# A change to a kernel

A Trainium2 kernel in raw Bass. Each change is traced through the code before it is run; then its result is given, and at the end why.

## The inputs

From the reference program:

~~~python
kernel_name = 'mk_decoder_preln_d1_seqx_r8_393b5d'
~~~

The reference program's inputs, by name, type and shape:

~~~text
x: float32 [16, 128, 256]
ctx_512: float32 [16, 128, 64]
L0_attn_Wq: float32 [256, 2048]
L0_attn_Wk: float32 [256, 512]
L0_attn_Wv: float32 [256, 512]
L0_attn_Wo: float32 [2048, 256]
L0_attn_lam: float32 [16]
L0_xattn_Wq: float32 [2048, 256]
L0_xattn_w_kc_q: float32 [16, 128, 192]
L0_xattn_w_kc_kv: float32 [16, 128, 64]
L0_xattn_W_qr: float32 [16, 192, 64]
L0_xattn_W_kr: float32 [16, 64, 64]
L0_xattn_Wo: float32 [256, 2048]
L0_ffn_gate_w: float32 [16, 256]
L0_ffn_w1: float32 [16, 352, 256]
L0_ffn_w2: float32 [16, 256, 176]
L0_ffn_shared_w1: float32 [704, 256]
L0_ffn_shared_w2: float32 [256, 352]
~~~

## The kernel

This version passes the check below. Parts that the changes do not touch are left out, as marked.

~~~python
import concourse.bass as bass
from concourse import mybir
from contextlib import ExitStack
B, S, DM = 16, 128, 256
KT = DM // 128
CB = 4
NC = B // CB
CW = CB * S
H, HG = 16, 4
NG = H // HG
UN = B
WINDOW = 64
# ... lines 13 to 15 left out
XQ, XC = 192, 64
XT = HG * XQ // 128
XP = HG // 2
E, EI, SI, TOPK = 16, 176, 352, 6
IT = (E * EI + 384) // 128
TG = 5
CG = IT // TG
KC = 64
RB_WQ, RB_KCQ = 0, HG * DM
RB_QR = RB_KCQ + HG * XQ
RB_KR = RB_QR + XP * 2 * 2 * XQ
# ... lines 27 to 33 stand in the diff
    if isinstance(value, int) and value <= 0:
        return
    eng.wait_ge(sem, value)
def decoder_kernel(nc, x, ctx_in, in_wqk, in_wv, in_wo, in_lam, in_taba, in_rawb, in_tabb, in_kvtab,
                   in_rawc, in_gate, ident, mask, out):
    f32, f32r, bf16 = mybir.dt.float32, mybir.dt.float32r, mybir.dt.bfloat16
    ALU, ACT, AX = mybir.AluOpType, mybir.ActivationFunctionType, mybir.AxisListType
    ctx = ExitStack()
    def sem(name):
        return ctx.enter_context(nc.semaphore(name))
    def sb(stack, name, shape, dt=f32):
        return stack.enter_context(nc.sbuf_tensor(name, shape, dt))
    with ctx:
        x_sb = sb(ctx, "x_sb", [128, B, DM])
        xnf = sb(ctx, "xnf", [128, KT, B * S])
# ... lines 49 to 54 left out
        rstd = sb(ctx, "rstd", [128, B])
        mhalf = sb(ctx, "mhalf", [128, B])
        idf = sb(ctx, "idf", [128, 128])
# ... lines 58 to 64 stand in the diff
        ratio = sb(ctx, "ratio", [128, 2, 4])
        rho = sb(ctx, "rho", [128, 2, 4])
        rsum = sb(ctx, "rsum", [128, 2, 4])
# ... lines 68 to 94 left out
        kvtab = sb(bm, "kvtab", [128, 2, XC])
# ... lines 96 to 98 left out
        qr = sb(bm, "qr", [128, 2, XP, CW])
        kvr = sb(bm, "kvr", [128, B, 2, XC])
        eb = sb(bm, "eb", [128, 2, HG, S])
        ob = sb(bm, "ob", [128, 2, XP, S])
# ... lines 103 to 120 stand in the diff
        g8 = sb(cm, "g8", [128, B, 8])
        ggt = sb(cm, "ggt", [128, B, E])
        geq = sb(cm, "geq", [128, B, E])
        gcum = sb(cm, "gcum", [128, B, E])
        gone = sb(cm, "gone", [128, B, E])
        gr1 = sb(cm, "gr1", [128, B, E])
        gr2 = sb(cm, "gr2", [128, B, E])
        gmx = sb(cm, "gmx", [128, B])
        gsum = sb(cm, "gsum", [128, B])
# ... lines 130 to 135 stand in the diff
            return ps[:, n, :]
        def quads(ap):
            return ap.rearrange("p (h k) -> p h k", k=S)
        s_x = [sem(f"x_loaded{c}") for c in range(NC)]
        s_const, s_mask, s_cst = sem("identity_loaded"), sem("mask_loaded"), sem("const_ready")
        ln_st, ln_ag, ln_var = sem("ln_stats"), sem("ln_aggr"), sem("ln_var")
        ln_rs, ln_xt = sem("ln_rstd"), sem("ln_token_major")
        ln_tp, ln_f = sem("ln_transposed"), sem("ln_feature_major")
        ln_h, ln_l, ln_l2 = sem("ln_high"), sem("ln_low_first_tile"), sem("ln_low_second_tile")
        a_raw, a_tab = sem("a_raw_loaded"), sem("a_tables_loaded")
        a_wvl, a_wld = sem("a_wv_loaded"), sem("a_weights_loaded")
# ... lines 147 to 153 left out
        a_o, a_wo, a_y, a_nl = sem("a_o_ready"), sem("a_out"), sem("a_x_added"), sem("a_nlam_ready")
        b_raw_s, b_ctx = sem("b_raw_loaded"), sem("b_ctx_loaded")
        b_kv, b_kz = sem("b_kv_step"), sem("b_kv_zeroed")
        b_kvp, b_kvc = sem("b_kv_transposed"), sem("b_kv_block")
        b_it, b_if, b_m = sem("b_item_done"), sem("b_item_taken"), sem("b_high_and_m_ready")
        b_qr, b_qs = sem("b_qr"), sem("b_qr_ready")
        b_sc, b_mx, b_ex = sem("b_scores"), sem("b_negmax"), sem("b_exp")
        b_rs, b_dn = sem("b_rsum"), sem("b_weights_normed")
        b_tp, b_pt, b_pv = sem("b_transposed"), sem("b_pt_ready"), sem("b_pv")
        b_o, b_wo, b_y = sem("b_o_ready"), sem("b_out"), sem("b_x_added")
        c_raw_s = sem("c_raw_loaded")
# ... lines 165 to 171 stand in the diff
        s_out, s_cst2, c_gws = sem("out_stored"), sem("mhalf_ready"), sem("c_gate_weights_loaded")
        block = ctx.enter_context(nc.Block())
        A_ITEMS = ["k", "k'", "q0", "q1", "q2", "q3", "v"]
        AN, AV = len(A_ITEMS), A_ITEMS.index("v")
        A_SLOT = {(0, 0): 0, (0, 1): 1, (1, 0): 2, (1, 1): 3, (2, 0): 4, (2, 1): 5, (3, 0): 6}
        AW = AN - 1
        A_EXTRA = {("first", 3, 1): [("ln", 3, 0)], ("first", 3, 2): [("ln", 3, 1)],
# ... lines 179 to 184 left out
                   ("drain", 1, 0): [("ln", 6, 0)], ("drain", 1, 1): [("ln", 6, 1)], ("drain", 1, 2): [("qb", 0)],
                   ("drain", 2, 0): [("qb", 1)], ("drain", 2, 2): [("qb", 2), ("qb", 3)]}
        def a_part(first, final, drain):
            return "first" if first else "final" if final else "drain" if drain else ""
        A_START, A_TURNS = [[0, 1, 2, 3], [4, 5, 6]], 4
        def bcast(tab):
# ... lines 191 to 214 stand in the diff
        A_S, B_S = [ps[:, 0:2, :], ps[:, 2:4, :]], [ps[:, 0, :], ps[:, 1, :]]
        PTB, OB, YB, PJ, QRB = 4, 5, 6, 7, 7
        C_G, C_U, C_C = [2, 3], [4, 5], [6, 7]
        def ln_bank(c, kt):
# ... lines 219 to 228 stand in the diff
                if c == 0:
                    sp.dma_start(idf[:, :], ident).then_inc(s_const, 16)
                sp.dma_start(x_sb[:, CB * c:CB * (c + 1), :],
                             x[CB * c:CB * (c + 1)].rearrange("b p d -> p b d")).then_inc(s_x[c], 16)
                if c == 0:
                    sp.dma_start(raw_a[:, :, :], in_wqk[0]).then_inc(a_raw, 16)
                if c == 1:
                    sp.dma_start(taba[:, :, :], in_taba).then_inc(a_tab, 16)
                    sp.dma_start(maskf[:, :], mask).then_inc(s_mask, 16)
            sp.dma_start(wv[:, :, :], in_wv).then_inc(a_wvl, 16)
            sp.dma_start(nlam[:, :], in_lam).then_inc(a_wld, 16)
            sp.dma_start(wo[:, :, :], in_wo).then_inc(a_wld, 16)
            sp.dma_start(raw_b[:, :], in_rawb[0]).then_inc(b_raw_s, 16)
            with sp.Fori(0, NG - 1) as g:
                sp.wait_ge(a_lo, g * AW + AW)
                sp.dma_start(raw_a[:, :, :], in_wqk[bass.ds(g + 1, 1)].rearrange("o p k n -> p (o k) n"))\
                  .then_inc(a_raw, 16)
            sp.wait_ge(a_pf, NG * NC * AN)
            sp.wait_ge(a_k, NG * NC)
# ... lines 248 to 260 stand in the diff
                  .then_inc(c_raw_s, 16)
            for c in range(NC):
                sp.wait_ge(c_y, (CG - 1) * NC + c + 1)
                sp.dma_start(out[CB * c:CB * (c + 1)].rearrange("b p d -> p b d"),
                             x_sb[:, CB * c:CB * (c + 1), :]).then_inc(s_out, 16)
            sp.wait_ge(c_raw_s, 16 * (CG + 1))
            sp.wait_ge(s_out, 16 * NC)
        @block.tensor
        def _(pe):
            def three_pass(out_ap, wh, wl, c):
                tok = slice(CW * c, CW * (c + 1))
                steps = [(w(kt), m[:, kt, tok]) for kt in range(KT) for w, m in ((wh, xnh), (wh, xnl), (wl, xnh))]
# ... lines 273 to 275 left out
            def ln_turn(m, kt, bk):
                pe.wait_ge(ln_xt, m + 1)
                for j in range(CB):
                    last = pe.transpose(quads(bank(bk))[:, j, :], xnt[:, m % 2, j, 128 * kt:128 * (kt + 1)], idf[:, :])
                last.then_inc(ln_tp, 1)
            def ln_ready(m):
                pe.wait_ge(ln_l, m + 1)
                pe.wait_ge(ln_l2, m + 1)
            def layer_norm(stage):
                for c in range(NC):
                    for kt in range(KT):
                        if c >= 2:
                            pe.wait_ge(ln_h, 2 * (stage * NC + c - 2) + kt + 1)
                        ln_turn(stage * NC + c, kt, ln_bank(c, kt))
# ... lines 290 to 406 left out
            def b_do(g_to, c, what, n):
# ... lines 408 to 426 left out
                bk = bank(2 + n_par(n))
# ... lines 428 to 443 left out
            place = [0]
            def prep_of(g_to, t):
                if isinstance(g_to, int) and g_to == 0:
# ... lines 447 to 455 stand in the diff
                        if u:
                            pe.wait_ge(ln_h, 2 * (2 * NC - 1) + 1)
# ... lines 458 to 471 stand in the diff
                    if j == 0:
                        pe.wait_ge(b_qs, (g * NC + (c + 1)) * XP)
                    wait(pe, b_ex, n - 1)
# ... lines 475 to 479 left out
                if two:
                    pe.wait_ge(b_dn, n - 1)
# ... lines 482 to 494 left out
                if not (first and u < 3):
                    if u == 3:
                        pe.wait_ge(b_if, b_item(g, 2, 2, ("wco", 1)) + 1)
                    pe.wait_ge(b_o, n - 2)
                    wait(pe, b_y, n - 3)
                    for p in range(XP):
                        last = pe.matmul(ps[:, YB, 0:DM], ob[:, (u - 3) % 2, p, :], wco[:, p, :],
# ... lines 502 to 507 stand in the diff
                    ln_turn(c, kt, ln_bank(c, kt))
                if c == 0:
                    ln_ready(0)
# ... lines 511 to 527 left out
            item = XT + 4
            for what in B_FIRST[item:]:
                b_do(0, 0, what, item - 1 if what[0] == "qr" else item)
                item += what[0] != "qr"
# ... lines 532 to 560 stand in the diff
                    wait(pe, c_y, g * NC + c)
                par = (TG * c + t) % 2
# ... lines 563 to 569 left out
            def c_unit(g, c, t, first=False):
                k = TG * c + t
                v = g * (NC * TG) + k
# ... lines 573 to 578 stand in the diff
                wait(pe, c_hu, v - 1)
# ... lines 580 to 586 stand in the diff
                for t in range(TG):
                    c_unit(0, c, t, first=True)
# ... lines 589 to 594 left out
        def _(dve):
            def ln_stats(m):
                c = m % NC
                if m < NC:
                    dve.wait_ge(s_x[c], 16)
                else:
                    dve.wait_ge((a_y, b_y)[m // NC - 1], (NG - 1) * UN + CB * (c + 1))
                seqs = range(CB * c, CB * (c + 1))
                for b in seqs:
                    last = dve.bn_stats(stats[:, b, :], x_sb[:, b, :])
                last.then_inc(ln_st, 1)
                dve.wait_ge(ln_st, m + 1)
                for b in seqs:
                    last = dve.bn_aggr(mv[:, b, :], stats[:, b, :])
                last.then_inc(ln_ag, 1)
                dve.wait_ge(ln_ag, m + 1)
                dve.tensor_scalar(veps[:, CB * c:CB * (c + 1)], mv[:, CB * c:CB * (c + 1), 1], LN_EPS, None,
                                  ALU.add).then_inc(ln_var, 1)
            def ln_norm(m):
                c = m % NC
                dve.wait_ge(ln_rs, m + 1)
                wait(dve, ln_tp, 2 * (m - 2) + 2)
                for j in range(CB):
                    b = CB * c + j
                    last = dve.tensor_scalar(xnt[:, c % 2, j, :], x_sb[:, b, :], mv[:, b, 0:1], rstd[:, b:b + 1],
                                             ALU.subtract, ALU.mult)
                last.then_inc(ln_xt, 1)
            def ln_low(m):
                tok = slice(CW * (m % NC), CW * (m % NC + 1))
                dve.wait_ge(ln_h, 2 * m + 1)
                dve.tensor_tensor(xnl[:, 0, tok], xnf[:, 0, tok], xnh[:, 0, tok].bitcast(f32),
                                  ALU.subtract).then_inc(ln_l, 1)
            def layer_norm(stage):
                first = stage * NC
                for m in range(first, first + NC):
                    ln_stats(m)
                for m in range(first, first + NC):
                    ln_norm(m)
                    if m > first:
                        ln_low(m - 1)
                ln_low(first + NC - 1)
# ... lines 636 to 703 left out
                def slot(s, between):
                    if not drain and (j, s) in A_SLOT and not (final and c == NC - 1):
                        a_take(g + 1 if c == NC - 1 else g, (c + 1) % NC, A_SLOT[j, s], between)
                    else:
                        between()
                    for what in A_EXTRA.get((a_part(first, final, drain), u, s), []):
                        if what[0] == "prep":
                            b_take(what, what[1], None, what[1], bank(PJ))
                        if what[0] == "qb":
                            b_take(what, BF // 2 + what[1], (BF // 2 + what[1]) % 2, None)
# ... lines 714 to 747 left out
            def b_take(what, n, par, m_done, bk=None):
                kind, t = what
                if kind == "qr":
                    return
                if bk is None:
                    bk = bank(2 + par)
# ... lines 754 to 758 left out
                elif kind == "prep":
                    dve.wait_ge(b_m, m_done + 1)
                    last = dve.tensor_tensor(wbl[:, t, :, :].rearrange("p k n -> p (k n)"), bk[:, 0:256],
                                             wbh[:, t, :, :].rearrange("p k n -> p (k n)").bitcast(f32), ALU.subtract)
# ... lines 763 to 776 stand in the diff
                    wait(dve, b_ex, n - 1)
                    dve.tensor_reduce(negmax[:, u % 2, 0:HG], quads(B_S[u % 2]), axis=AX.X, op=ALU.max,
                                      negate=True).then_inc(b_mx, 1)
                if not (first and u < 1) and not (drain and u >= 1):
                    par = (u - 1) % 2
                    dve.wait_ge(b_ex, n)
                    wait(dve, b_dn, n - 2)
                    dve.reciprocal(rsum[:, par, :], sums[:, par, 0:HG]).then_inc(b_rs, 1)
                slot(1)
# ... lines 786 to 793 stand in the diff
            ln_low(0)
            dve.wait_ge(a_tab, 16)
# ... lines 796 to 798 left out
            dve.tensor_copy(idb[:, :], idf[:, :]).then_inc(s_cst, 1)
# ... lines 800 to 820 left out
            item = XT + 4
            for what in B_FIRST[item:]:
                b_take(what, item, item % 2, what[1])
                item += what[0] != "qr"
# ... lines 825 to 877 stand in the diff
                    dst = x_sb[:, CB * c + 2 * i:CB * c + 2 * i + 2, :].rearrange("p b d -> p (b d)")
                    last = dve.tensor_tensor(dst, bank(i), dst, ALU.add)
                last.then_inc(c_y, 1)
            def c_unit(g, c, t, first=False):
                k = TG * c + t
                v, par = g * (NC * TG) + k, k % 2
                dve.wait_ge(c_u, v + 1)
# ... lines 885 to 890 stand in the diff
                dve.tensor_tensor(hhl[:, par, :], hh[:, par, :], hhh[:, par, :].bitcast(f32), ALU.subtract)\
# ... lines 892 to 897 stand in the diff
            with dve.Fori(1, CG) as g:
                for c in range(NC):
# ... lines 900 to 903 left out
        def _(act):
            def copy(dst, src):
                return act.activation(dst, src, ACT.Copy)
            def ln_take(m, kt, bk):
                tok = slice(CW * (m % NC), CW * (m % NC + 1))
                act.wait_ge(ln_tp, 2 * m + kt + 1)
                copy(xnf[:, kt, tok], bank(bk)).then_inc(ln_f, 1)
                copy(xnh[:, kt, tok], bank(bk)).then_inc(ln_h, 1)
            def layer_norm(stage):
                for c in range(NC):
                    for kt in range(KT):
                        ln_take(stage * NC + c, kt, ln_bank(c, kt))
# ... lines 916 to 983 left out
            def b_take(g_to, c, what, n, par, bk=None):
                kind, t = what
                if kind == "qr":
                    act.wait_ge(b_qr, (g_to * NC + c) * XP + (t + 1))
                    copy(qr[:, c % 2, t, :], bank(QRB)).then_inc(b_qs, 1)
                elif kind == "prep":
                    act.wait_ge(b_it, n + 1)
                    if bk is None:
# ... lines 992 to 1006 stand in the diff
                if two:
                    act.wait_ge(b_tp, n - 1)
                    wait(act, b_pv, n - 3)
                    copy(pt[:, u % 2, :, :], quads(bank(PTB))).then_inc(b_pt, 1)
                if not drain:
                    exps(n, u, 1, b_mx, b_ex, b_dn, lambda m, h: eb[:, u % 2, h, :])
                slot(1)
                if two:
# ... lines 1015 to 1022 stand in the diff
                for kt in range(KT):
                    ln_take(c, kt, ln_bank(c, kt))
# ... lines 1025 to 1037 left out
            act.wait_ge(a_wo, NG * UN)
            for what in B_STEP:
                b_take(0, 0, what, None, None)
# ... lines 1041 to 1074 stand in the diff
            for c in range(NC):
                for t in range(TG):
                    c_unit(0, c, t, first=True)
# ... lines 1078 to 1082 left out
        def _(pool):
            def ln_rstd(m):
                cs = slice(CB * (m % NC), CB * (m % NC + 1))
                pool.wait_ge(ln_var, m + 1)
                pool.tensor_tensor(rstd[:, cs], veps[:, cs], mhalf[:, cs], ALU.pow).then_inc(ln_rs, 1)
            def ln_low(m):
                tok = slice(CW * (m % NC), CW * (m % NC + 1))
                pool.wait_ge(ln_h, 2 * m + 2)
                pool.tensor_tensor(xnl[:, 1, tok], xnf[:, 1, tok], xnh[:, 1, tok].bitcast(f32),
                                   ALU.subtract).then_inc(ln_l2, 1)
            def layer_norm(stage):
                for m in range(stage * NC, (stage + 1) * NC):
                    ln_rstd(m)
                for m in range(stage * NC, (stage + 1) * NC):
                    ln_low(m)
# ... lines 1098 to 1107 left out
            def norm(n, par, ready, done, free, src, rec):
                pool.wait_ge(ready, n + 1)
                wait(pool, free, n - 1)
                pool.tensor_tensor(dnorm[:, par, :, :], src[:, par, :, :],
                                   rec[:, par, :].unsqueeze(2).broadcast_to([128, HG, S]), ALU.mult).then_inc(done, 1)
# ... lines 1113 to 1128 left out
                        if (j, s) in A_SLOT and A_SLOT[j, s] != AV:
                            a_low(g + 1, A_SLOT[j, s])
# ... lines 1131 to 1136 stand in the diff
                      ("drain", 0): [(ln_rstd, 6)]}
            pool.memset(mhalf[:, :], -0.5).then_inc(s_cst2, 1)
            pool.wait_ge(s_cst2, 1)
# ... lines 1140 to 1160 left out
            ln_low(2 * NC - 2)
            ln_rstd(2 * NC - 1)
            for u in range(1, UN):
# ... lines 1164 to 1181 stand in the diff
            for t in range(TG - 1):
                c_low(CG, t)
_OUT = ((B, S, DM), "float32")
def _tables(np):
# ... lines 1186 to 1196 left out
    a_tab = np.stack([cc(c, s) / 8, cc(s, c) / 8, cc(c, -c), cc(-s, s), cc(c, c), cc(s, s)], axis=1)
# ... lines 1198 to 1200 left out
    b_tab = np.stack([np.tile(cq, (2, 1)).reshape(3, 128, S), np.tile(sq, (2, 1)).reshape(3, 128, S)])
    b_tab = b_tab.transpose(2, 1, 0, 3)
# ... lines 1203 to 1207 left out
    sel = np.zeros((CG + 1, 128, TG, 128))
# ... lines 1209 to 1216 left out
def kernel(**inputs):
# ... lines 1218 to 1221 left out
    a_tab, b_tab, kvtab, mask, ident, sel = _tables(np)
# ... lines 1223 to 1225 left out
    def again(a):
        return np.concatenate([a, a[:1]], axis=0)
# ... lines 1228 to 1235 left out
    a_lam = np.broadcast_to(w["L0_attn_lam"][None, :], (128, H))
# ... lines 1237 to 1240 left out
    b_raw = np.zeros((NG, 128, RB_N), f)
# ... lines 1242 to 1262 left out
    dn = dn.reshape(CG, TG, 128, DM).transpose(0, 2, 1, 3)
    c_raw = again(np.concatenate([gu, dn], axis=3).reshape(CG, 128, TG * RC_T))
    c_raw = np.concatenate([c_raw, sel.reshape(CG + 1, 128, TG * 128)], axis=2)
# ... lines 1266 to 1272 stand in the diff
        a = np.ascontiguousarray(a)
        arrays[f"{name}_dram"] = a
        args[name] = nc.dram_tensor(f"{name}_dram", a.shape, mybir.dt.from_np(a.dtype), kind="ExternalInput").ap()
# ... lines 1276 to 1280 left out
~~~

## The check

Each version is built for the chip and then run in the instruction-level simulator with its race detector on. The run must end, and the outputs must be finite and agree with the reference within bounds. A version can fail by a data race, a semaphore race, a deadlock, NaN or inf, wrong values, a read of memory that it has not written, or a refusal by the build. The simulator fills memory that was never written with NaN and refuses most reads of bytes that still belong to an earlier tile.

## Change 1, to the kernel above

~~~diff
--- before.py
+++ after.py
@@ -27,7 +27,9 @@
 RB_KV = RB_KR + XP * 128
 RB_WO = RB_KV + HG * XC
 RB_N = RB_WO + HG * DM
-GATE_STEPS = 20
+GATE_STEPS = 21
+GP = 2
+GB = B // GP
 RC_T = 2 * KT * 128 + DM
 RC_N = TG * RC_T + TG * 128
 def wait(eng, sem, value):
@@ -58,7 +60,9 @@
         idb = sb(ctx, "idb", [128, 128], bf16)
         maskf = sb(ctx, "maskf", [128, 128])
         maskb = sb(ctx, "maskb", [128, 128], bf16)
-        raw_b = sb(ctx, "raw_b", [128, RB_N])
+        raw_w = sb(ctx, "raw_w", [128, max(RB_N, RC_N)])
+        raw_b, raw_c = raw_w[:, 0:RB_N], raw_w[:, 0:RC_N]
+        gw = sb(ctx, "gw", [128, KT, E])
         negmax = sb(ctx, "negmax", [128, 2, 8])
         sums = sb(ctx, "sums", [128, 2, 8])
         rec2 = sb(ctx, "rec2", [128, 2, 4])
@@ -103,18 +107,15 @@
         wco = sb(bm, "wco", [128, XP, DM])
         bm.close()
         cm = ExitStack()
-        raw_c = sb(cm, "raw_c", [128, RC_N])
         wch = sb(cm, "wch", [128, TG, RC_T], f32r)
         wcl = sb(cm, "wcl", [128, TG, RC_T], f32r)
-        sel = sb(cm, "sel", [KC, TG, 128], bf16)
-        gw = sb(cm, "gw", [128, KT, E])
-        combt = sb(cm, "combt", [KC, B * S], bf16)
-        cmb = sb(cm, "cmb", [128, B, KC], bf16)
         sg = sb(cm, "sg", [128, 2, CW])
         hu = sb(cm, "hu", [128, 2, CW])
         hh = sb(cm, "hh", [128, 2, CW])
         hhh = sb(cm, "hhh", [128, 2, CW], f32r)
-        hhl = sb(cm, "hhl", [128, 2, CW], f32r)
+        combt = sb(cm, "combt", [KC, B * S], bf16)
+        cmb = sb(cm, "cmb", [128, B, KC], bf16)
+        sel = sb(cm, "sel", [KC, TG, 128], bf16)
         gl = sb(cm, "gl", [128, B, E])
         ge = sb(cm, "ge", [128, B, E])
         gp = sb(cm, "gp", [128, B, E])
@@ -130,6 +131,7 @@
         grec = sb(cm, "grec", [128, B])
         gn = sb(cm, "gn", [128, B])
         glim = sb(cm, "glim", [128, B])
+        hhl = sb(cm, "hhl", [128, 2, CW], f32r)
         cm.close()
         ps = ctx.enter_context(nc.psum_tensor("ps", [128, 8, 512], f32))
         def bank(n):
@@ -165,7 +167,7 @@
         c_hi, c_lo = sem("c_w_high"), sem("c_w_low")
         c_lg, c_gs, c_ge = sem("c_logits"), sem("c_gate_step"), sem("c_gate_exp")
         c_ct, c_cc = sem("c_comb_transposed"), sem("c_comb_ready")
-        c_g, c_u, c_c = sem("c_gate_done"), sem("c_up_done"), sem("c_comb_spread")
+        c_z, c_g, c_u, c_c = sem("c_gate_constants"), sem("c_gate_done"), sem("c_up_done"), sem("c_comb_spread")
         c_sg, c_hu, c_h = sem("c_silu"), sem("c_silu_up"), sem("c_hidden_ready")
         c_hr, c_l = sem("c_hidden_high"), sem("c_hidden_low")
         c_dn, c_y = sem("c_down_done"), sem("c_x_added")
@@ -191,24 +193,32 @@
             return tab.unsqueeze(1).broadcast_to([128, CB, S])
         B_STEP = [("qb", 0), ("qb", 1), ("qb", 2), ("qb", 3), ("qr", 0), ("qb", 4), ("qb", 5), ("qr", 1)]
         B_PREP = {(10, 1): 0, (11, 0): 1, (11, 1): 2, (12, 0): 3, (12, 1): 4, (13, 0): 5}
-        def b_slot(u, s):
+        def b_slot(u, s, final=False):
+            if final and u >= UN - CB:
+                return []
+            if final and s < 2:
+                return [B_STEP[2 * (u % CB) + s]]
             if s == 2:
                 return [("wco", 0), ("wco", 1)] if u == 2 else []
             return [B_STEP[2 * (u % CB) + s]] + ([("prep", B_PREP[u, s])] if (u, s) in B_PREP else [])
-        B_PLACE = {}
-        for u_ in range(UN):
-            for s_ in range(3):
-                for what_ in b_slot(u_, s_):
-                    if what_[0] != "qr":
-                        B_PLACE[u_, s_, what_] = len(B_PLACE)
+        B_PLACES = {False: {}, True: {}}
+        for final_, places_ in B_PLACES.items():
+            for u_ in range(UN):
+                for s_ in range(3):
+                    for what_ in b_slot(u_, s_, final_):
+                        if what_[0] != "qr":
+                            places_[u_, s_, what_] = len(places_)
+        B_PLACE = B_PLACES[False]
         BN = len(B_PLACE)
+        def b_places(g):
+            return B_PLACES[isinstance(g, int) and g == NG - 1]
         B_FIRST = [("prep", t) for t in range(XT)] + B_STEP
         BF = 2 * XT
         assert BN % 2 == 0 and BF % 2 == 0
         def b_item(g, u, s, what):
-            return g * BN + (BF + B_PLACE[u, s, what])
+            return g * BN + (BF + b_places(g)[u, s, what])
         def b_last(g, u, s, kind, t):
-            ahead = [B_PLACE[k] for k in B_PLACE if k[2] == (kind, t) and (k[0], k[1]) <= (u, s)]
+            ahead = [n for k, n in b_places(g).items() if k[2] == (kind, t) and (k[0], k[1]) <= (u, s)]
             if ahead:
                 return g * BN + (BF + max(ahead))
             return (g - 1) * BN + (BF + max(B_PLACE[k] for k in B_PLACE if k[2] == (kind, t)))
@@ -219,10 +229,11 @@
             return 2 * (c % 2) + kt
         def a_over(eng):
             eng.wait_ge(a_y, NG * UN)
-        def b_over(eng):
-            eng.wait_ge(b_y, NG * UN)
-            eng.wait_ge(b_if, BF + NG * BN)
-            eng.wait_ge(b_qs, XP * (NG * NC + 1))
+        B_EXTRA = {("final", 12, 0): [("ln", 8, 0, 2), ("ln", 8, 1, 3)],
+                   ("final", 13, 0): [("ln", 9, 0, 7), ("ln", 9, 1, 2)],
+                   ("final", 14, 0): [("logits", 0, 3)],
+                   ("drain", 1, 0): [("ln", 10, 0, 2), ("ln", 10, 1, 3)],
+                   ("drain", 2, 2): [("comb", 0, 7), ("comb", 1, 0)]}
         @block.sync
         def _(sp):
             for c in range(NC):
@@ -248,13 +259,13 @@
             sp.dma_start(kvin[:, :, :], ctx_in.rearrange("b p d -> p b d")).then_inc(b_ctx, 16)
             sp.dma_start(kvtab[:, :, :], in_kvtab).then_inc(b_ctx, 16)
             sp.dma_start(tabb[:, :, :, :], in_tabb).then_inc(b_ctx, 16)
-            with sp.Fori(0, NG) as g:
+            sp.dma_start(gw[:, :, :], in_gate).then_inc(c_gws, 16)
+            with sp.Fori(0, NG - 1) as g:
                 sp.wait_ge(b_if, g * BN + (BF + B_PLACE[2, 2, ("wco", 1)] + 1))
                 sp.dma_start(raw_b[:, :], in_rawb[bass.ds(g + 1, 1)].rearrange("o p n -> p (o n)"))\
                   .then_inc(b_raw_s, 16)
-            b_over(sp)
+            sp.wait_ge(b_if, b_item(NG - 1, 2, 2, ("wco", 1)) + 1)
             sp.dma_start(raw_c[:, :], in_rawc[0]).then_inc(c_raw_s, 16)
-            sp.dma_start(gw[:, :, :], in_gate).then_inc(c_gws, 16)
             with sp.Fori(0, CG) as g:
                 sp.wait_ge(c_lo, g * TG + TG)
                 sp.dma_start(raw_c[:, :], in_rawc[bass.ds(g + 1, 1)].rearrange("o p n -> p (o n)"))\
@@ -447,9 +458,25 @@
                     return t
                 slots = [k for k in B_PLACE if k[2] == ("prep", t)]
                 return (g_to - 1) * BN + (BF + B_PLACE[slots[0]])
-            def b_unit(g, u, first=False, drain=False):
+            def b_unit(g, u, first=False, final=False, drain=False):
                 n, c, j = g * UN + u, u // CB, u % CB
                 def slot(s):
+                    for what in B_EXTRA.get((a_part(first, final, drain), u, s), []):
+                        if what[0] == "ln":
+                            if u == 13 and what[2] == 1:
+                                pe.wait_ge(ln_h, 2 * 8 + 1)
+                            if u == 12:
+                                pe.wait_ge(b_if, BF + (NG - 1) * BN + len(B_PLACES[True]))
+                            if u == 13 and what[2] == 0:
+                                pe.wait_ge(b_qs, XP * NG * NC)
+                            if drain:
+                                pe.wait_ge(ln_h, 2 * 9 + 2)
+                                pe.wait_ge(c_gs, 1)
+                            ln_turn(*what[1:])
+                        elif what[0] == "logits":
+                            c_logits(*what[1:])
+                        else:
+                            c_turn(*what[1:])
                     if drain:
                         return
                     if first and s == 1 and u < KT:
@@ -458,14 +485,14 @@
                         ln_turn(2 * NC - 1, u, QRB)
                     if first and c < NC - 1 and (u % CB, s) == (0, 0):
                         ln_ready(NC + c + 1)
-                    for what in b_slot(u, s):
+                    for what in b_slot(u, s, final):
                         ahead = c == NC - 1 or what[0] == "prep"
                         g_to = g + 1 if ahead and what[0] != "wco" else g
                         if what[0] == "qr":
                             item = b_last(g, u, s, "qb", 3 * what[1] + 2)
                         else:
                             item = b_item(g, u, s, what)
-                            place[0] = B_PLACE[u, s, what]
+                            place[0] = b_places(g)[u, s, what]
                         b_do(g_to, (c + 1) % NC, what, item)
                 slot(0)
                 if not drain:
@@ -502,6 +529,23 @@
                                          start=p == 0, stop=p == XP - 1)
                     last.then_inc(b_wo, 1)
                 slot(2)
+            def c_logits(p, bk):
+                pe.wait_ge(c_gws, 16)
+                pe.wait_ge(ln_f, (2 * NC + (p + 1) * NC // GP) * KT)
+                if p == 0:
+                    pe.wait_ge(ln_h, 2 * 8 + 2)
+                for i in range(GB):
+                    b = GB * p + i
+                    for kt in range(KT):
+                        last = pe.matmul(ps[:, bk, E * i:E * (i + 1)], xnf[:, kt, S * b:S * (b + 1)], gw[:, kt, :],
+                                         start=kt == 0, stop=kt == KT - 1)
+                last.then_inc(c_lg, 1)
+            def c_turn(r, bk):
+                pe.wait_ge(c_gs, (r // (NC // GP) + 1) * GATE_STEPS)
+                tb = ps[0:KC, bk, :].bitcast(bf16)
+                for j in range(CB):
+                    last = pe.transpose(tb[:, S * j:S * (j + 1)], cmb[:, CB * r + j, :], idb[:, :])
+                last.then_inc(c_ct, 1)
             pe.wait_ge(s_const, 16)
             for c in range(len(A_START)):
                 for kt in range(KT):
@@ -532,29 +576,15 @@
             pe.wait_ge(a_y, NG * UN)
             for u in range(UN):
                 b_unit(0, u, first=True)
-            with pe.Fori(1, NG) as g:
+            with pe.Fori(1, NG - 1) as g:
                 for u in range(UN):
                     b_unit(g, u)
+            for u in range(UN):
+                b_unit(NG - 1, u, final=True)
             for u in range(3):
                 b_unit(NG, u, drain=True)
-            layer_norm(2)
-            pe.wait_ge(c_gws, 16)
-            pe.wait_ge(ln_f, 3 * NC * KT)
-            for b in range(B):
-                for kt in range(KT):
-                    last = pe.matmul(ps[:, 4, E * b:E * (b + 1)], xnf[:, kt, S * b:S * (b + 1)], gw[:, kt, :],
-                                     start=kt == 0, stop=kt == KT - 1)
-            last.then_inc(c_lg, 1)
-            pe.wait_ge(c_gs, GATE_STEPS)
-            for r in range(NC):
-                tb = ps[0:KC, 5, :].bitcast(bf16)
-                if r >= 1:
-                    pe.wait_ge(c_cc, r)
-                for j in range(CB):
-                    last = pe.transpose(tb[:, S * j:S * (j + 1)], cmb[:, CB * r + j, :], idb[:, :])
-                last.then_inc(c_ct, 1)
-            pe.wait_ge(c_cc, NC)
-            ln_ready(3 * NC - 1)
+            pe.wait_ge(b_y, NG * UN)
+            pe.wait_ge(c_cc, NC // GP)
             def c_down(v, g, c, t):
                 pe.wait_ge(c_l, v + 1)
                 if t == 0:
@@ -573,6 +603,8 @@
                 if c == 0:
                     pe.wait_ge(c_lo, g * TG + (t + 1))
                 tok = slice(CW * c, CW * (c + 1))
+                if first and t == 0:
+                    ln_ready(2 * NC + c)
                 wait(pe, c_sg, v - 1)
                 three_pass(bank(C_G[k % 2]), lambda kt: wch[:, t, 128 * kt:128 * (kt + 1)],
                            lambda kt: wcl[:, t, 128 * kt:128 * (kt + 1)], c).then_inc(c_g, 1)
@@ -580,7 +612,18 @@
                 three_pass(bank(C_U[k % 2]), lambda kt: wch[:, t, 256 + 128 * kt:384 + 128 * kt],
                            lambda kt: wcl[:, t, 256 + 128 * kt:384 + 128 * kt], c).then_inc(c_u, 1)
                 wait(pe, c_h, v - 1)
+                if first and k == 2:
+                    c_logits(1, C_C[0])
+                    pe.wait_ge(c_gs, GATE_STEPS + 1)
+                if first and k in (6, 8):
+                    c_turn(k // 2 - 1, C_C[0])
+                    pe.wait_ge(c_cc, k // 2)
                 pe.matmul(bank(C_C[k % 2]), sel[:, t, :], combt[:, tok], start=True, stop=True).then_inc(c_c, 1)
+                if first and k == 0:
+                    for kt in range(KT):
+                        ln_turn(3 * NC - 1, kt, kt)
+                if first and k == 1:
+                    pe.wait_ge(ln_h, 3 * NC * KT)
                 if not (first and k == 0):
                     c_down(v - 1, g if k else g - 1, ((k - 1) // TG) % NC, (k - 1) % TG)
             for c in range(NC):
@@ -763,14 +806,14 @@
                 else:
                     last = dve.tensor_copy(wco[:, t, :], bk[:, 0:DM])
                 last.then_inc(b_if, 1)
-            def b_unit(g, u, first=False, drain=False):
+            def b_unit(g, u, first=False, final=False, drain=False):
                 n = g * UN + u
                 def slot(s):
                     if drain:
                         return
-                    for what in b_slot(u, s):
+                    for what in b_slot(u, s, final):
                         if what[0] != "qr":
-                            b_take(what, b_item(g, u, s, what), B_PLACE[u, s, what] % 2, (g + 1) * XT + what[1])
+                            b_take(what, b_item(g, u, s, what), b_places(g)[u, s, what] % 2, (g + 1) * XT + what[1])
                 slot(0)
                 if not drain:
                     dve.wait_ge(b_sc, n + 1)
@@ -786,8 +829,70 @@
                 if not (first and u < 3):
                     add_x((u - 3) % UN, b_wo, n - 3, b_y)
                 slot(2)
+                if final or drain:
+                    for f, *arg in B_SIDE.get((a_part(first, final, drain), u), []):
+                        f(*arg)
                 if first and u == 2:
                     ln_low(2 * NC - 1)
+            B_SIDE = {("final", 7): [(lambda: ln_stats(8),)], ("final", 8): [(lambda: ln_norm(8),)],
+                      ("final", 11): [(lambda: ln_stats(9),)], ("final", 12): [(lambda: ln_norm(9),), (lambda: ln_low(8),)],
+                      ("final", 13): [(lambda: ln_low(9),), (lambda: c_zero(0),)],
+                      ("final", 14): [(lambda: gate_take(0, 3),), (lambda: gate(0, 0),)],
+                      ("final", 15): [(lambda: gate(0, 1),), (lambda: gate(0, 2),), (lambda: ln_stats(10),)],
+                      ("drain", 0): [(lambda: ln_norm(10),), (lambda: gate(0, 3),)],
+                      ("drain", 1): [(lambda: gate(0, 4),)], ("drain", 2): [(lambda: ln_low(10),), (lambda: ln_stats(11),)]}
+            steps = [0]
+            def step(ins):
+                steps[0] += 1
+                ins.then_inc(c_gs, 1)
+                dve.wait_ge(c_gs, steps[0])
+            def c_zero(_):
+                dve.wait_ge(b_qr, XP * NG * NC)
+                dve.memset(cmb[:, :, :], 0.0).then_inc(c_z, 1)
+                dve.memset(gone[:, :, :], 1.0).then_inc(c_z, 1)
+                dve.wait_ge(c_z, 2)
+                dve.memset(cmb[:, :, 3 * E:3 * E + 1], 1.0)
+                dve.memset(gone[:, :, 0:1], 0.0)
+            def gate_take(p, bk):
+                dve.wait_ge(c_lg, p + 1)
+                step(dve.tensor_copy(gl[:, GB * p:GB * (p + 1), :],
+                                     ps[:, bk, 0:GB * E].rearrange("p (b e) -> p b e", e=E)))
+            def gate(p, i):
+                bs = slice(GB * p, GB * (p + 1))
+                flat = "p b e -> p (b e)"
+                def over_e(ap):
+                    return ap.unsqueeze(2).broadcast_to([128, GB, E])
+                thr = g8[:, bs, TOPK - 1:TOPK].broadcast_to([128, GB, E])
+                if i == 0:
+                    step(dve.tensor_reduce(gmx[:, bs], gl[:, bs, :], axis=AX.X, op=ALU.max, negate=True))
+                    step(dve.tensor_tensor(gl[:, bs, :], gl[:, bs, :], over_e(gmx[:, bs]), ALU.add))
+                elif i == 1:
+                    dve.wait_ge(c_ge, p + 1)
+                    step(dve.tensor_reduce(gsum[:, bs], ge[:, bs, :], axis=AX.X, op=ALU.add))
+                    step(dve.reciprocal(grec[:, bs], gsum[:, bs]))
+                    step(dve.tensor_tensor(gp[:, bs, :], ge[:, bs, :], over_e(grec[:, bs]), ALU.mult))
+                    for b in range(GB * p, GB * (p + 1)):
+                        last = dve.max(g8[:, b, :], gp[:, b, :])
+                    step(last)
+                elif i == 2:
+                    step(dve.tensor_tensor(ggt[:, bs, :], gp[:, bs, :], thr, ALU.is_gt))
+                    step(dve.tensor_tensor(geq[:, bs, :], gp[:, bs, :], thr, ALU.is_equal))
+                    step(dve.tensor_reduce(gn[:, bs], ggt[:, bs, :], axis=AX.X, op=ALU.add))
+                    step(dve.tensor_scalar(glim[:, bs], gn[:, bs], -1.0, float(TOPK), ALU.mult, ALU.add))
+                    step(dve.tensor_tensor_scan(gcum[:, bs, :].rearrange(flat), gone[:, bs, :].rearrange(flat),
+                                                geq[:, bs, :].rearrange(flat), 0.0, ALU.mult, ALU.add))
+                elif i == 3:
+                    step(dve.tensor_tensor(gcum[:, bs, :], gcum[:, bs, :], over_e(glim[:, bs]), ALU.is_le))
+                    step(dve.tensor_tensor(gcum[:, bs, :], gcum[:, bs, :], geq[:, bs, :], ALU.mult))
+                    step(dve.tensor_tensor(gcum[:, bs, :], gcum[:, bs, :], ggt[:, bs, :], ALU.add))
+                    step(dve.tensor_tensor(gp[:, bs, :], gp[:, bs, :], gcum[:, bs, :], ALU.mult))
+                else:
+                    step(dve.tensor_copy(cmb[:, bs, 0:E], gp[:, bs, :]))
+                    step(dve.tensor_tensor(gr1[:, bs, :], gp[:, bs, :], cmb[:, bs, 0:E], ALU.subtract))
+                    step(dve.tensor_copy(cmb[:, bs, E:2 * E], gr1[:, bs, :]))
+                    step(dve.tensor_tensor(gr2[:, bs, :], gr1[:, bs, :], cmb[:, bs, E:2 * E], ALU.subtract))
+                    step(dve.tensor_copy(cmb[:, bs, 2 * E:3 * E], gr2[:, bs, :]))
+                    assert steps[0] == (p + 1) * GATE_STEPS
             ln_stats(0)
             ln_norm(0)
             ln_stats(1)
@@ -825,53 +930,13 @@
             ln_norm(2 * NC - 1)
             for u in range(UN):
                 b_unit(0, u, first=True)
-            with dve.Fori(1, NG) as g:
+            with dve.Fori(1, NG - 1) as g:
                 for u in range(UN):
                     b_unit(g, u)
+            for u in range(UN):
+                b_unit(NG - 1, u, final=True)
             for u in range(3):
                 b_unit(NG, u, drain=True)
-            b_over(dve)
-            layer_norm(2)
-            steps = [0]
-            def step(ins):
-                steps[0] += 1
-                ins.then_inc(c_gs, 1)
-                dve.wait_ge(c_gs, steps[0])
-            def over_e(ap):
-                return ap.unsqueeze(2).broadcast_to([128, B, E])
-            logits = ps[:, 4, 0:B * E].rearrange("p (b e) -> p b e", e=E)
-            dve.memset(cmb[:, :, :], 0.0)
-            dve.memset(gone[:, :, :], 1.0)
-            dve.wait_ge(c_lg, 1)
-            step(dve.tensor_reduce(gmx[:, :], logits, axis=AX.X, op=ALU.max, negate=True))
-            step(dve.tensor_tensor(gl[:, :, :], logits, over_e(gmx[:, :]), ALU.add))
-            dve.memset(cmb[:, :, 3 * E:3 * E + 1], 1.0)
-            dve.memset(gone[:, :, 0:1], 0.0)
-            dve.wait_ge(c_ge, 1)
-            step(dve.tensor_reduce(gsum[:, :], ge[:, :, :], axis=AX.X, op=ALU.add))
-            step(dve.reciprocal(grec[:, :], gsum[:, :]))
-            step(dve.tensor_tensor(gp[:, :, :], ge[:, :, :], over_e(grec[:, :]), ALU.mult))
-            for b in range(B):
-                last = dve.max(g8[:, b, :], gp[:, b, :])
-            step(last)
-            thr = g8[:, :, TOPK - 1:TOPK].broadcast_to([128, B, E])
-            step(dve.tensor_tensor(ggt[:, :, :], gp[:, :, :], thr, ALU.is_gt))
-            step(dve.tensor_tensor(geq[:, :, :], gp[:, :, :], thr, ALU.is_equal))
-            step(dve.tensor_reduce(gn[:, :], ggt[:, :, :], axis=AX.X, op=ALU.add))
-            step(dve.tensor_scalar(glim[:, :], gn[:, :], -1.0, float(TOPK), ALU.mult, ALU.add))
-            flat = "p b e -> p (b e)"
-            step(dve.tensor_tensor_scan(gcum[:, :, :].rearrange(flat), gone[:, :, :].rearrange(flat),
-                                        geq[:, :, :].rearrange(flat), 0.0, ALU.mult, ALU.add))
-            step(dve.tensor_tensor(gcum[:, :, :], gcum[:, :, :], over_e(glim[:, :]), ALU.is_le))
-            step(dve.tensor_tensor(gcum[:, :, :], gcum[:, :, :], geq[:, :, :], ALU.mult))
-            step(dve.tensor_tensor(gcum[:, :, :], gcum[:, :, :], ggt[:, :, :], ALU.add))
-            step(dve.tensor_tensor(gp[:, :, :], gp[:, :, :], gcum[:, :, :], ALU.mult))
-            step(dve.tensor_copy(cmb[:, :, 0:E], gp[:, :, :]))
-            step(dve.tensor_tensor(gr1[:, :, :], gp[:, :, :], cmb[:, :, 0:E], ALU.subtract))
-            step(dve.tensor_copy(cmb[:, :, E:2 * E], gr1[:, :, :]))
-            step(dve.tensor_tensor(gr2[:, :, :], gr1[:, :, :], cmb[:, :, E:2 * E], ALU.subtract))
-            step(dve.tensor_copy(cmb[:, :, 2 * E:3 * E], gr2[:, :, :]))
-            assert steps[0] == GATE_STEPS
             def c_add(v, c, added):
                 dve.wait_ge(c_dn, v + 1)
                 for i in range(2):
@@ -885,6 +950,8 @@
                 dve.wait_ge(c_sg, v + 1)
                 dve.tensor_tensor(hu[:, par, :], bank(C_U[par]), sg[:, par, :], ALU.mult).then_inc(c_hu, 1)
                 dve.wait_ge(c_hu, v + 1)
+                if first and k == 2:
+                    gate_take(1, C_C[0])
                 dve.wait_ge(c_c, v + 1)
                 dve.tensor_tensor(hh[:, par, :], bank(C_C[par]), hu[:, par, :], ALU.mult).then_inc(c_h, 1)
                 dve.wait_ge(c_hr, v + 1)
@@ -892,6 +959,18 @@
                    .then_inc(c_l, 1)
                 if t == 0 and not (first and k == 0):
                     c_add(v - 1, (c - 1) % NC, None)
+                if first and k == 1:
+                    ln_low(3 * NC - 1)
+                if first and k == 2:
+                    gate(1, 0)
+                if first and k == 3:
+                    gate(1, 1)
+                if first and k == 4:
+                    gate(1, 2)
+                if first and k == 5:
+                    gate(1, 3)
+                    gate(1, 4)
+            ln_norm(3 * NC - 1)
             for c in range(NC):
                 for t in range(TG):
                     c_unit(0, c, t, first=True)
@@ -992,15 +1071,26 @@
                         bk = bank(2 + par)
                     copy(wbh[:, t, :, :].rearrange("p k n -> p (k n)"), bk[:, 0:256])
                     copy(mq[:, t, :, :].rearrange("p k n -> p (k n)"), bk[:, 256:512]).then_inc(b_m, 1)
-            def b_unit(g, u, first=False, drain=False):
+            def b_unit(g, u, first=False, final=False, drain=False):
                 n, c = g * UN + u, u // CB
                 def slot(s):
+                    for what in B_EXTRA.get((a_part(first, final, drain), u, s), []):
+                        if what[0] == "ln":
+                            ln_take(*what[1:])
+                        elif what[0] == "comb":
+                            c_take_comb(*what[1:])
+                    if final and s == 2 and u >= UN - CB:
+                        c_high(0, u - (UN - CB))
+                    if final and (u, s) == (UN - 1, 2):
+                        c_high(0, TG - 1)
+                    if final and (u, s) == (UN - 1, 1):
+                        gate_exp(0)
                     if drain:
                         return
-                    for what in b_slot(u, s):
+                    for what in b_slot(u, s, final):
                         if what[0] in ("qr", "prep"):
                             item = None if what[0] == "qr" else b_item(g, u, s, what)
-                            par = None if item is None else B_PLACE[u, s, what] % 2
+                            par = None if item is None else b_places(g)[u, s, what] % 2
                             b_take(g + 1 if c == NC - 1 else g, (c + 1) % NC, what, item, par)
                 slot(0)
                 two = not (first and u < 2) and not (drain and u >= 2)
@@ -1015,8 +1105,21 @@
                     act.wait_ge(b_pv, n - 1)
                     wait(act, b_wo, n - 3)
                     copy(ob[:, (u - 2) % 2, :, :].rearrange("p k n -> p (k n)"), ps[:, OB, 0:XP * S]).then_inc(b_o, 1)
+                slot(2)
                 if first and u < KT:
                     ln_take(2 * NC - 1, u, QRB)
+            def c_high(g_to, t):
+                act.wait_ge(c_raw_s, g_to * 16 + 16)
+                s0 = TG * RC_T + 128 * t
+                copy(sel[:, t, :], raw_c[0:KC, s0:s0 + 128])
+                copy(wch[:, t, :], raw_c[:, RC_T * t:RC_T * (t + 1)]).then_inc(c_hi, 1)
+            def gate_exp(p):
+                bs = slice(GB * p, GB * (p + 1))
+                act.wait_ge(c_gs, p * GATE_STEPS + 3)
+                act.activation(ge[:, bs, :], gl[:, bs, :], ACT.Exp).then_inc(c_ge, 1)
+            def c_take_comb(r, bk):
+                act.wait_ge(c_ct, r + 1)
+                copy(combt[:, CW * r:CW * (r + 1)], ps[0:KC, bk, :].bitcast(bf16)[:, 0:CW]).then_inc(c_cc, 1)
             for tile in range(2):
                 a_high(0, tile)
             for c in range(len(A_START)):
@@ -1041,34 +1144,29 @@
             act.wait_ge(a_dn, NG * UN)
             for u in range(UN):
                 b_unit(0, u, first=True)
-            with act.Fori(1, NG) as g:
+            with act.Fori(1, NG - 1) as g:
                 for u in range(UN):
                     b_unit(g, u)
-            for u in range(2):
+            for u in range(UN):
+                b_unit(NG - 1, u, final=True)
+            for u in range(3):
                 b_unit(NG, u, drain=True)
-            def c_high(g_to, t):
-                act.wait_ge(c_raw_s, g_to * 16 + 16)
-                s0 = TG * RC_T + 128 * t
-                copy(sel[:, t, :], raw_c[0:KC, s0:s0 + 128])
-                copy(wch[:, t, :], raw_c[:, RC_T * t:RC_T * (t + 1)]).then_inc(c_hi, 1)
-            b_over(act)
-            layer_norm(2)
-            for t in range(TG):
-                c_high(0, t)
-            act.wait_ge(c_gs, 2)
-            act.activation(ge[:, :, :], gl[:, :, :], ACT.Exp).then_inc(c_ge, 1)
-            for r in range(NC):
-                act.wait_ge(c_ct, r + 1)
-                copy(combt[:, CW * r:CW * (r + 1)], ps[0:KC, 5, :].bitcast(bf16)[:, 0:CW]).then_inc(c_cc, 1)
             def c_unit(g, c, t, first=False):
                 k = TG * c + t
                 v, par = g * (NC * TG) + k, k % 2
                 act.wait_ge(c_g, v + 1)
                 wait(act, c_hu, v - 1)
                 act.activation(sg[:, par, :], bank(C_G[par]), ACT.Silu).then_inc(c_sg, 1)
+                if first and k in (6, 8):
+                    c_take_comb(k // 2 - 1, C_C[0])
                 act.wait_ge(c_h, v + 1)
                 wait(act, c_dn, v - 1)
                 copy(hhh[:, par, :], hh[:, par, :]).then_inc(c_hr, 1)
+                if first and k == 0:
+                    for kt in range(KT):
+                        ln_take(3 * NC - 1, kt, kt)
+                if first and k == 2:
+                    gate_exp(1)
                 if (c == NC - 1 and t >= 1) or (k == 0 and not first):
                     act.wait_ge(c_dn, v)
                     c_high(g if k == 0 else g + 1, (t - 1) % TG)
@@ -1131,6 +1229,10 @@
             def kbd_zero(_):
                 pool.wait_ge(a_sc, NG * UN - CB)
                 pool.memset(kbd[:, :, :, :], 0.0).then_inc(b_kz, 1)
+            def c_low(g_to, t):
+                pool.wait_ge(c_hi, g_to * TG + (t + 1))
+                pool.tensor_tensor(wcl[:, t, :], raw_c[:, RC_T * t:RC_T * (t + 1)], wch[:, t, :].bitcast(f32),
+                                   ALU.subtract).then_inc(c_lo, 1)
             A_SIDE = {("first", 4): [(ln_low, 3)],
                       ("final", 8): [(ln_rstd, 4)], ("final", 12): [(ln_low, 4), (kbd_zero, 0)],
                       ("final", 13): [(ln_rstd, 5)], ("final", 15): [(ln_low, 5)],
@@ -1164,18 +1266,27 @@
                 norm(u - 1, (u - 1) % 2, b_rs, b_dn, b_tp, eb, rsum)
                 if u == 2:
                     ln_low(2 * NC - 1)
-            with pool.Fori(1, NG) as g:
+            with pool.Fori(1, NG - 1) as g:
                 for u in range(UN):
                     norm(g * UN + (u - 1), (u - 1) % 2, b_rs, b_dn, b_tp, eb, rsum)
-            norm(NG * UN - 1, (UN - 1) % 2, b_rs, b_dn, b_tp, eb, rsum)
-            def c_low(g_to, t):
-                pool.wait_ge(c_hi, g_to * TG + (t + 1))
-                pool.tensor_tensor(wcl[:, t, :], raw_c[:, RC_T * t:RC_T * (t + 1)], wch[:, t, :].bitcast(f32),
-                                   ALU.subtract).then_inc(c_lo, 1)
-            b_over(pool)
-            layer_norm(2)
-            for t in range(TG):
+            for u in range(UN + 1):
+                n = (NG - 1) * UN + u - 1
+                norm(n, n % 2, b_rs, b_dn, b_tp, eb, rsum)
+                if u == 7:
+                    ln_rstd(2 * NC)
+                if u == 11:
+                    ln_rstd(2 * NC + 1)
+                if u in (12, 13):
+                    ln_low(2 * NC + u - 12)
+                if u in (14, 15):
+                    c_low(0, u - 14)
+                if u == 15:
+                    ln_rstd(2 * NC + 2)
+            for t in range(2, TG):
                 c_low(0, t)
+            ln_low(2 * NC + 2)
+            ln_rstd(3 * NC - 1)
+            ln_low(3 * NC - 1)
             with pool.Fori(1, CG) as g:
                 for t in range(TG):
                     c_low(g, t)
@@ -1266,7 +1377,7 @@
     c_gate = rows(w["L0_ffn_gate_w"].T)
     nc = _bacc.Bacc("TRN2", target_bir_lowering=False, num_devices=1)
     given = dict(x=w["x"], ctx_in=w["ctx_512"], in_wqk=np.stack(a_wqk), in_wv=a_wv, in_wo=a_wo,
-                 in_lam=a_lam, in_taba=a_tab, in_rawb=again(b_raw), in_tabb=b_tab, in_kvtab=kvtab, in_rawc=c_raw,
+                 in_lam=a_lam, in_taba=a_tab, in_rawb=b_raw, in_tabb=b_tab, in_kvtab=kvtab, in_rawc=c_raw,
                  in_gate=c_gate, ident=ident, mask=mask)
     arrays, args = {}, {}
     for name, a in given.items():
~~~

### Trace

1. The hunks, in order.
   - `GATE_STEPS` becomes 21, with `GP = 2` and `GB = 8`.
   - `raw_b` and `raw_c` become views of one `raw_w`, and `gw` moves to the outer stack.
   - The `cm` buffers are reordered, with `hhl` last. Semaphore `c_z` is new.
   - `b_slot` and the place tables gain a final variant. `b_over` goes and `B_EXTRA` comes.
   - SP loads `gw` earlier, runs `NG - 1` trips, and loads `raw_c` after the last `wco` item.
   - PE `b_unit` gets extras on banks 2, 3, 7 and 0. `c_logits` and `c_turn` are new, and the `c_unit` extras use banks 0, 1 and 6.
   - DVE gets `B_SIDE`, `c_zero`, `gate_take`, a split `gate`, and a `c_unit` with gate work.
   - ACT gets extras, an early `c_high`, `gate_exp`, `c_take_comb` and three drain units.
   - Pool gets an early `ln_rstd`, `ln_low` and `c_low`.
   - The host drops `again(b_raw)`.

2. Sizes. `RB_N` = 1024 + 768 + 1536 + 256 + 256 + 1024 = 4864. `RC_T` = 768 and `RC_N` = 3840 + 640 = 4480. `raw_w` therefore stays at 4864 columns, and only `gw` (2·16 floats) is new outside `cm`. Growth is small.

3. `raw_w` reuse. Is a `raw_b` reader still active when SP loads `raw_c`? SP waits `b_item(NG - 1, 2, 2, ("wco", 1)) + 1`. In the final group `b_slot` issues no prep, and `wco` comes at u = 2 only. The older loop used the same point to reload `raw_b`. The `kvr` and `qr` work reads other buffers as far as printed. The readers of the `RB_*` parts are in lines left out.

4. Final item count. `b_slot(u, s, True)` gives `B_STEP` entries for u = 0..11 and s = 0, 1. That is 24 entries less 6 `qr`, or 18, plus two `wco`, or 20. PE at u = 12 waits `BF + (NG - 1) * BN + len(B_PLACES[True])`, which DVE reaches by the end of its u = 11 slots. No cycle arises.
   - The `qr` count: the base 2 plus 2 for each block change makes `XP * NG * NC` once the last block's next-group entries are dropped. The wait at u = 13 matches.

5. Gate semaphore count. `gate_take` makes 1, part 0 brings 3, part 1 brings 7, part 2 brings 12, part 3 brings 16 and part 4 brings 21. This equals `GATE_STEPS`, so the assertion holds. `gate_exp(0)` waits 3, after the subtraction. It is issued at ACT u = 15, s = 1, while DVE makes 3 at the end of its u = 14. DVE's `c_ge` wait comes at the end of u = 15, after ACT's slot 1. No deadlock shows.

6. Bank 2 and 3 extras.
   - `ln(8, 0, 2)` and `ln(8, 1, 3)` come at u = 12.
   - Bank 2 again at u = 13 waits `ln_h` 17, the reader of tile 0.
   - Logits on bank 3 at u = 14 wait `ln_h` 18.
   - Drain 1 waits `ln_h` 20 and `c_gs` 1, and that 1 is `gate_take`'s completed read of bank 3.
   - Each of these writes has its reader covered.

7. Bank 7 at u = 13. PE's `ln_turn(9, 0, 7)` follows the u = 12 `YB` matmul. Has DVE's `add_x` read it? `ln_turn` waits `ln_xt` 10, made by `ln_norm(9)`. DVE issues that in `B_SIDE` of u = 12, after that unit's `add_x`. The Trainium skill's PSUM page gives VectorE a strict FIFO queue. `ln_stats`, `ln_ag` and similar waits are not on the adder itself, but `ln_norm(9)` starts behind the reader in that queue. The later `YB` matmul of u = 13 depends on lines left out for the ACT reader.

8. Bank 7 at drain u = 2. The entry is `("drain", 2, 2): [("comb", 0, 7), ("comb", 1, 0)]`, and `YB` is 7. Let N = `NG * UN`, so n = N + 2.
   - PE issues, in order, `wait(pe, b_y, n - 3)`, which asks for N − 1 adds. It then issues the matmuls into `ps[:, YB, 0:DM]` with `b_wo` reaching N, then `slot(2)`.
   - `slot(2)` calls `c_turn(0, 7)`. Its only wait is `c_gs` ≥ (0 // 2 + 1)·21 = 21. It then transposes into `ps[0:KC, 7, :]`.

9. What does 21 prove? DVE's `B_SIDE` has `("drain", 1): gate(0, 4)`, so 21 is reached during DVE's drain u = 1. DVE's drain u = 2 then runs `add_x((u - 3) % UN, b_wo, n - 3, b_y)`, which adds the bank 7 product just made, and is the one that brings `b_y` to N. So `c_gs` = 21 precedes that read and says nothing of it.
   - After `b_wo` = N, DVE may read bank 7 while PE writes the transposes there.
   - PE's `pe.wait_ge(b_y, NG * UN)` stands after the drain loop, too late for this.

10. Do the bytes overlap? The four transposes fill 4·128 bf16 = 1024 bytes, fp32 columns 0 to 255, on partitions 0 to 63. The adder takes `DM` = 256 columns on 128 partitions. The overlap on 64 partitions is full. The body of `add_x` is left out, but its arguments name `b_wo` as ready and `b_y` as done, so its read cannot precede `b_wo` = N.
   - Could another PE wait stand between? `c_turn` is printed whole and the drain extra for u = 2 adds none. The `b_y` wait before the matmul asks N − 1.
   - The same page says that a TensorE write and a VectorE read in one bank and quadrant at once raise an error and spoil the read. The semaphores leave this pair unordered on every schedule.

11. Remaining places, briefly.
   - `c_turn(1, 0)` uses bank 0, a score bank. Its last scores are unit 14's, already consumed by the exponentials that fed earlier PE work.
   - `c_take_comb(0, 7)` waits `c_ct` 1, and ACT now runs three drain units, so it is issued.
   - `c_unit` with k = 2 puts logits in bank 6. `gate_take(1, C_C[0])` reads it and PE waits `c_gs` 22, so the spread matmul follows the read.
   - k = 6 and 8 wait `c_gs` 42, made by DVE at k = 5. PE then waits `c_cc` 3 and 4 before it overwrites bank 6.
   - `wch` written early over `bm` bytes depends on sizes partly left out.

12. Weighing. Build and counts look sound, and no cycle was found. The one fault that printed lines fix is the unordered pair on bank 7: PE's `c_turn(0, 7)` against DVE's last `add_x`. It is met at the end of the second attention phase, before any output is compared. The forecast is a data race reported by the detector.

Verdict before the run: it fails with a data race (chance of passing: 6 in 100).

### Result

The version passed the check.

## Why change 1 passed

A near version deadlocked:

~~~text
DeadlockException: Deadlock detected!
simulate(): machine quiescent with 32 timeline(s) still parked — deadlock:
  core 0 I-10531: parked on SemWait { wait: SyncWait { sync_type: semaphore, id: 180, ant_name: Some("c_hidden_ready"), wait_mode: sem_ge_imm, wait_value: Some(3), wait_reg: None }, receive_overhead_ns: 4 }
  core 0 I-11416: parked on SemWait { wait: SyncWait { sync_type: semaphore, id: 167, ant_name: Some("c_w_high"), wait_mode: sem_ge_reg, wait_value: None, wait_reg: Some("Pool_tmp_11413") }, receive_overhead_ns: 35 }
[cut]
~~~

From that version to this one:

~~~diff
--- before.py
+++ after.py
@@ -951,8 +951,7 @@
                 dve.tensor_tensor(hu[:, par, :], bank(C_U[par]), sg[:, par, :], ALU.mult).then_inc(c_hu, 1)
                 dve.wait_ge(c_hu, v + 1)
-                dve.wait_ge(c_c, v + 1)
                 if first and k == 2:
                     gate_take(1, C_C[0])
-                    dve.wait_ge(c_c, v + 1)
+                dve.wait_ge(c_c, v + 1)
                 dve.tensor_tensor(hh[:, par, :], bank(C_C[par]), hu[:, par, :], ALU.mult).then_inc(c_h, 1)
                 dve.wait_ge(c_hr, v + 1)
~~~

The easiest place to break is `c_unit` at `first and k == 2`, where v = 2. PE runs `c_logits(1, C_C[0])` into bank 6, then `pe.wait_ge(c_gs, GATE_STEPS + 1)`, that is 22, and only then the spread matmul that brings `c_c` to 3. DVE produces 22 in `gate_take(1, C_C[0])`, which needs `c_lg` at 2. Here it stands before `dve.wait_ge(c_c, v + 1)`, so the chain is logits, copy, matmul, product. The near version waited for `c_c` = 3 first, while PE waited for `c_gs` = 22: a cycle. Its message shows `c_hidden_ready` parked at 3, which fits ACT's `act.wait_ge(c_h, v + 1)`; Pool's wait on `c_w_high` is likely a consequence.

Bank 7 is safe too. `PTB, OB, YB, PJ, QRB = 4, 5, 6, 7, 7` puts the output product in bank 6. Bank 7's `qr` reader is covered by `pe.wait_ge(b_qs, XP * NG * NC)`, and its layer-norm reader by `pe.wait_ge(ln_h, 2 * 9 + 2)` ahead of `("comb", 0, 7)`. Bank 6 is released by `pe.wait_ge(b_y, NG * UN)`. The deciding rule comes from the code: an increment must not stand behind a wait that depends on it.

On a chip. No chip run of this version is shown, and a pass in the simulator leaves that open.

The trace in hindsight. Step 8 went wrong: "and `YB` is 7". The printed assignment `PTB, OB, YB, PJ, QRB = 4, 5, 6, 7, 7` gives 6. Steps 9, 10 and 12 rest on that slip: `c_turn(0, 7)` and the last `add_x` use different banks, so neither the byte overlap nor the bank conflict exists. The count of 21 was right but irrelevant to `YB`.

Step 7 has the same error. The reader to order there was ACT's `copy(qr[:, c % 2, t, :], bank(QRB))`, and the `b_qs` wait does it. The last bank 7 reader before `("comb", 0, 7)` is `ln_take(9, 0, 7)`, closed by the `ln_h` wait of 20.

Step 11 reached the delicate place at k = 2 and found PE's wait of 22, but never placed DVE's `dve.wait_ge(c_c, v + 1)` relative to `gate_take`, which is what separates this version from the deadlock.

To carry over. When a change lends a PSUM bank to new work, resolve each bank alias from its printed assignment before claiming a conflict. Where the borrowed bank is drained inside a handshake, check that the drain's increment precedes any wait on the matmul held back for it.
